# A change to a kernel

A Trainium2 kernel in raw Bass. Each change is traced through the code before it is run; then its result is given, and at the end why.

## The inputs

The reference program's inputs, by name, type and shape:

~~~text
x: float32 [4, 512, 512]
ctx_2048: float32 [4, 64, 512]
mask_BxSxS2_ff0: float32 [4, 512, 64]
g_xattn: float32 [2]
g_ffn: float32 [2]
L0_xattn_wq: float32 [512, 2048]
L0_xattn_wk: float32 [512, 512]
L0_xattn_wv: float32 [512, 512]
L0_xattn_wo: float32 [2048, 512]
L0_xattn_wk_ctx: float32 [512, 512]
L0_xattn_wv_ctx: float32 [512, 512]
L0_xattn_q_norm_w: float32 [128]
L0_xattn_k_norm_w: float32 [128]
L0_ffn_gate_w: float32 [16, 512]
L0_ffn_w_gate: float32 [16, 512, 352]
L0_ffn_w_up: float32 [16, 512, 352]
L0_ffn_w_down: float32 [16, 352, 512]
L0_ffn_sw_gate: float32 [512, 704]
L0_ffn_sw_up: float32 [512, 704]
L0_ffn_sw_down: float32 [704, 512]
L1_xattn_wq: float32 [512, 512]
L1_xattn_bq: float32 [512]
L1_xattn_wk: float32 [512, 512]
L1_xattn_bk: float32 [512]
L1_xattn_wv: float32 [512, 512]
L1_xattn_bv: float32 [512]
L1_xattn_wo: float32 [512, 512]
L1_xattn_bo: float32 [512]
L1_ffn_w1: float32 [2048, 512]
L1_ffn_g1: float32 [512]
L1_ffn_w2: float32 [2048, 512]
L1_ffn_g2: float32 [512]
L1_ffn_w3: float32 [512, 2048]
L1_ffn_g3: float32 [2048]
~~~

## The kernel

This version passes the check below. Parts that the changes do not touch are left out, as marked.

~~~python
from contextlib import ExitStack
import numpy as np
import concourse.bass as bass
from concourse import mybir
F32 = mybir.dt.float32
F32R = mybir.dt.float32r
BF16 = mybir.dt.bfloat16
F16 = mybir.dt.float16
I32 = mybir.dt.int32
ALU = mybir.AluOpType
ACT = mybir.ActivationFunctionType
AX = mybir.AxisListType
P = 128
B = 4
L = 512
D = 512
KD = D // P
NT = B * L // P
BT = L // P
T = 64
HD = 128
KVH = 4
GH = 4
KEYS = T + L
E = 16
TOPK = 4
I = 352
IS = 704
CAP = 256
# ... lines 30 to 42 left out
        self.eng, self.sem, self.before, self.count = eng, sem, 0, 0
    def base(self, before):
        self.before, self.count = before, 0
# ... lines 46 to 50 left out
class Scope:
    def __init__(self, nc, ctx, stage):
        self.nc, self.ctx, self.stage, self.sems = nc, ctx, stage, []
# ... lines 54 to 57 left out
    def sb(self, name, shape, dt=F32):
        return self.ctx.enter_context(self.nc.sbuf_tensor(f"{self.stage}_{name}", shape, dt))
    def ps(self, name, shape, dt=F32):
        return self.ctx.enter_context(self.nc.psum_tensor(f"{self.stage}_{name}", shape, dt))
    def sem(self, name):
        self.sems.append(self.nc.alloc_semaphore(f"{self.stage}_{name}"))
        return self.sems[-1]
def hold(eng):
    eng.nop(nofuse=True)
def mm3(pe, out, lhs_hi, lhs_lo, rhs_hi, rhs_lo, first, last):
    pe.matmul(out, lhs_hi, rhs_lo, start=first, stop=False)
    pe.matmul(out, lhs_lo, rhs_hi, start=False, stop=False)
    return pe.matmul(out, lhs_hi, rhs_hi, start=False, stop=last)
def attention0_stage(nc, x, ident, tri, gates, xT, xh, xl, next_weights, next_loaded, xn_dram, x_in, ctx_in, wq_in, wk_in, wv_in, wo_in, wkc_in, wvc_in, qw_in, kw_in, g_xattn, g_ffn,
# ... lines 72 to 170 left out
    with ExitStack() as ctx:
        s_ = Scope(nc, ctx, "a0")
        raw = s_.sb("raw", [P, KD, 512])
# ... lines 174 to 199 left out
        ssc, msc, src = (s_.sb(n, [P, 2, KVH]) for n in ("ssc", "msc", "src"))
# ... lines 201 to 220 left out
        TR = s_.ps("TR", [P, 2, 512])
# ... lines 222 to 250 left out
        SPLIT = KEYS // 2
        def pair(t, h):
            at = 0 if keys(t) <= 512 else 512 - SPLIT
            return S[:, 2 * (h % 2):2 * (h % 2) + 2].rearrange("p a n -> p (a n)")[:, at:at + keys(t)]
        def tok(t):
# ... lines 256 to 258 left out
        def rows(kt):
            return T if kt == 0 else P
        with nc.Block() as block:
            @block.sync
            def _(sp):
                def load_pair(g, dst, first_in, second_in, sem):
                    for a, src in enumerate((first_in, second_in)):
                        sp.dma_start(dst[:, :, a], src[:, bass.ds(g * HD, HD)].rearrange("(k p) n -> p k n", p=P)).then_inc(sem, 16)
                def load_q(g):
                    sp.dma_start(raw[:], wq_in[:, bass.ds(g * GH * HD, GH * HD)].rearrange("(k p) n -> p k n", p=P)).then_inc(raw_loaded, 16)
                def load_o(g):
                    sp.dma_start(raw[:], wo_in[bass.ds(g * GH * HD, GH * HD), :].rearrange("(k p) n -> p k n", p=P)).then_inc(raw_loaded, 16)
# ... lines 271 to 292 left out
                sp.dma_start(ident[:], consts["ident"]).then_inc(ident_loaded, 16)
# ... lines 294 to 325 left out
                for s in range(SLOTS):
# ... lines 327 to 346 left out
                    for i in range(3):
# ... lines 348 to 352 left out
                        if (s, i) in TERNS:
                            n = TERNS[s, i]
                            sp.wait_ge(piece_used, PIECES + n + 1)
                            store_tern(n)
# ... lines 357 to 365 stand in the diff
                        sp.wait_ge(total_stored, 16)
                        sp.dma_start(pw[:, 0, 0:3 * P], total_dram.rearrange("p j -> (p j)").partition_broadcast(P)).then_inc(total_loaded, 16)
                        sp.wait_ge(mean_ready, 1)
                        load_piece(PIECES)
# ... lines 370 to 379 left out
            def _(act):
                act.wait_ge(ident_loaded, 16)
                act.activation(ident_b[:], ident[:], ACT.Copy).then_inc(half_ready, 1)
                def do(name, i, s, m):
                    if name == "z":
                        act.wait_ge(ctx_turned, i + 1)
                        act.activation(ctxT[i], TR[:, TR_USE["Z", i, 0][0]].rearrange("p (k t) -> p k t", k=KD),
                                       ACT.Copy).then_inc(ctx_copied, 1)
                    if name == "r" and s < SLOTS and row(s, 5, i) is not None:
                        t = row(s, 5, i)
                        act.wait_ge(xn_turned, t + 1)
                        act.activation(xT[:, :, tok(t)], TR[:, TR_USE["R", t, 0][0]].rearrange("p (k t) -> p k t", k=KD),
                                       ACT.Copy).then_inc(xT_ready, 1)
                    if name == "u" and (s == BEGIN or s % PERIOD == PERIOD - 3):
                        t = 0 if s == BEGIN else s + 3
                        if live(t, 0):
                            act.wait_ge(wkv_loaded, 32 * (t // PERIOD + 1))
                            until(act, kv_full, tile, t - 1, m)
                            act.activation(wkvh[:], wkv.rearrange("p k a n -> p k (a n)"), ACT.Copy).then_inc(kvh_ready, 1)
# ... lines 399 to 403 left out
                    if name == "h":
                        act.wait_ge(ck_turned, i + 1)
                        act.activation(kcT[:, i], TR[:, TR_USE["H", i, 0][0]].rearrange("p (h n) -> p h n", h=KVH), ACT.Copy).then_inc(ck_copied, 1)
                    if name == "d":
                        act.wait_ge(cv_full, i + 1)
                        act.activation(vc[:, i], A[:, A_USE["G", i, 0][0]], ACT.Copy).then_inc(cv_copied, 1)
# ... lines 410 to 412 left out
                    if name == "L" and s == SLOTS:
                        act.wait_ge(xT_ready, PERIOD + BT)
                        for k in (0, 2):
                            act.activation(xh[:, k:k + 2], xT[:, k:k + 2, 0:L], ACT.Copy).then_inc(xh_ready, 1)
                    if name == "w" and (s == BEGIN or s % PERIOD in (1, PERIOD - 2)):
                        part = 1 if s % PERIOD == 1 else 0
                        t = 0 if s == BEGIN else s + (2, -1)[part]
                        if live(t, 0):
                            until(act, raw_loaded, loads(part), t, m)
                            until(act, (q_full, wo_full)[part], (tile, opened)[part], t - 1, m)
                            for k in range(KD):
                                act.activation(whi[:, part, k], raw[:, k], ACT.Copy).then_inc(whi_ready, 1)
# ... lines 425 to 428 left out
                    if name == "x" and live(s, 3):
# ... lines 430 to 433 left out
                        act.activation(xch[:, t % 2], xT[:, :, tok(t)], ACT.Copy).then_inc(xhi_ready, 1)
# ... lines 435 to 446 left out
                    if name == "g" and live(s, -1):
                        t = s - 1
                        until(act, p_turned, turn(i), t, m)
                        act.activation(pT[0:rows(i), i % 2], TR[0:rows(i), TR_USE["P", t, i][0]], ACT.Copy).then_inc(pT_ready, 1)
                    if name == "o" and live(s, -1):
                        t = s - 1
                        until(act, o_full, tile, t, m)
                        act.activation(oth[:], A[:, A_USE["V", t, 0][0]], ACT.Copy).then_inc(o_hi, 1)
                    if name == "k" and live(s, 1):
                        t = s + 1
                        until(act, k_turned, tile, t, m)
                        act.activation(kT[:, par(t), key_cols(t)], TR[:, TR_USE["K", t, 0][0], 0:P], ACT.Copy).then_inc(kT_ready, 1)
                    if name == "t" and live(s, 1):
                        t = s + 1
                        until(act, q_turned, tile, t, m)
                        act.activation(qT[:, t % 2], TR[:, TR_USE["T", t, 0][0]], ACT.Copy).then_inc(qT_ready, 1)
                    if name == "v" and live(s, 2):
# ... lines 464 to 468 left out
                        act.activation(vf[:, par(t), 1 + t % BT], bank[:, HD:2 * HD], ACT.Copy).then_inc(kv_act, 1)
# ... lines 470 to 478 left out
            def _(ve):
                ve.memset(mhalf[:], -0.5).then_inc(tab_ready, 1)
                ve.memset(heps[:], HD * 1e-6).then_inc(tab_ready, 1)
                def do(name, i, s, m):
# ... lines 483 to 494 left out
                    if name == "X" and row(s, 5, i) is not None:
# ... lines 496 to 502 left out
                        ve.tensor_scalar(xn[:, u], x[:, t % PERIOD], mv[:, u, 0:1], rstd[:, u:u + 1], ALU.subtract, ALU.mult).then_inc(xn_ready, 1)
                    if name == "r":
# ... lines 505 to 507 left out
                        ve.tensor_copy(xT[:, :, tok(t)], S[:, i].rearrange("p (k t) -> p k t", k=KD)).then_inc(xT_ready, 1)
                    if name == "L" and s == SLOTS + 1:
                        for n, k in enumerate((0, 2)):
                            ve.wait_ge(xh_ready, n + 1)
                            ve.tensor_tensor(xl[:, k:k + 2], xT[:, k:k + 2, 0:L], xh[:, k:k + 2].bitcast(F32), ALU.subtract).then_inc(xl_ready, 1)
# ... lines 513 to 516 left out
                    if name == "u":
                        ve.wait_ge(kvh_ready, 1)
                        ve.tensor_tensor(wkvl[:], wkv.rearrange("p k a n -> p k (a n)"), wkvh[:].bitcast(F32), ALU.subtract).then_inc(kvl_ready, 1)
# ... lines 520 to 550 left out
                    if name == "j" and (s, i) in TERNS:
# ... lines 552 to 559 left out
                        ve.scalar_tensor_tensor(tern[:, u], pw[:, u], thr[:, j:j + 1], below, ALU.is_gt, ALU.subtract).then_inc(piece_used, 1)
# ... lines 561 to 600 left out
            def _(pool):
                pool.wait_ge(tab_ready, 2)
                def do(name, i, s, m):
# ... lines 604 to 607 left out
                    if name == "w" and (s == BEGIN or s % PERIOD in (1, PERIOD - 2)):
                        part = 1 if s % PERIOD == 1 else 0
                        t = 0 if s == BEGIN else s + (2, -1)[part]
                        if live(t, 0):
                            for k in range(KD):
                                until(pool, whi_ready, chunk(part, k), t, m)
                                pool.tensor_tensor(wlo[:, part, k], raw[:, k], whi[:, part, k].bitcast(F32),
                                                   ALU.subtract).then_inc(wlo_ready, 1)
                    if name == "x" and live(s, 3):
                        t = s + 3
                        until(pool, xhi_ready, tile, t, m)
                        pool.tensor_tensor(xcl[:, t % 2], xT[:, :, tok(t)], xch[:, t % 2].bitcast(F32), ALU.subtract).then_inc(xlo_ready, 1)
# ... lines 620 to 636 left out
                    if name == "u" and s % PERIOD == PERIOD - 3:
                        t = s + 3
                        if live(t, 0):
                            pool.wait_ge(kvh_ready, t // PERIOD + 1)
                            pool.tensor_tensor(wkvl[:], wkv.rearrange("p k a n -> p k (a n)"), wkvh[:].bitcast(F32), ALU.subtract).then_inc(kvl_ready, 1)
                    if name == "c":
# ... lines 643 to 645 left out
                        pool.tensor_tensor(src[:, i], msc[:, i], mhalf[:, 0:KVH], ALU.pow).then_inc(ck_rs, 1)
                        pool.wait_ge(ck_done, i + 1)
                        pool.wait_ge(ck_rs, i + 1)
                        pool.tensor_tensor(kc[:, i], kc[:, i], src[:, i].unsqueeze(2).broadcast_to([P, KVH, HD]), ALU.mult).then_inc(ck_ready, 1)
                walk(pool, POOL_ORDER, do)
            @block.tensor
            def _(pe):
# ... lines 653 to 665 left out
                        sem, count = {"P": (pT_ready, turn(before[2])), "T": (qT_ready, tile), "K": (kT_ready, tile),
                                      "Z": (ctx_copied, tile), "R": (xT_ready, tile), "H": (ck_copied, tile)}[before[0]]
                        until(pe, sem, count, before[1], m)
                    return TR[:, bank]
                def do(name, i, s, m):
# ... lines 671 to 711 left out
                    if name == "S":
# ... lines 713 to 720 left out
                        pieces = [(0, nk)] if nk <= 512 else [(0, SPLIT), (SPLIT, nk)]
# ... lines 722 to 724 left out
                    if name == "W":
# ... lines 726 to 730 left out
                        bank, hq = A[:, A_USE["W", t, 0][0]], slice(i * P, (i + 1) * P)
                        last = mm3(pe, bank, oth[:, hq], otl[:, hq], whi[:, 1, i], wlo[:, 1, i], i == 0, i == GH - 1)
                        if i == GH - 1:
                            last.then_inc(wo_full, 1)
                    if name == "k":
# ... lines 736 to 741 left out
                        for k in (2 * i, 2 * i + 1):
                            last = mm3(pe, bank, xch[:, t % 2, k], xcl[:, t % 2, k], wkvh[:, k], wkvl[:, k], k == 0, k == KD - 1)
                        if i == 1:
                            last.then_inc(kv_full, 1)
                    if name == "q":
# ... lines 747 to 750 left out
                        last = mm3(pe, A[:, A_USE["q", t, 0][0]], xch[:, t % 2, i], xcl[:, t % 2, i], whi[:, 0, i], wlo[:, 0, i],
# ... lines 752 to 754 left out
                    if name == "P":
# ... lines 756 to 761 left out
                        for h in range(GH):
                            last = pe.transpose(bank[:, h * P:(h + 1) * P], pr[t % 2][:, h, c0:c0 + P], ident[:])
                        last.then_inc(p_turned, 1)
                    if name == "V":
# ... lines 766 to 771 left out
                        r, nkt = slice(0, rows(i)), t % BT + 2
# ... lines 773 to 775 left out
                    if name == "K":
                        until(pe, q_ready, tile, t, m)
                        bank = bank_of_TR("K", t, 0, s, m)
                        pe.transpose(bank[:, 0:P], qa[:, t % 2, GH], ident[:]).then_inc(k_turned, 1)
                    if name == "T":
                        until(pe, q_ready, tile, t, m)
                        bank = bank_of_TR("T", t, 0, s, m)
                        for h in range(GH):
                            last = pe.transpose(bank[:, h * P:(h + 1) * P], qa[:, t % 2, h], ident[:])
                        last.then_inc(q_turned, 1)
                walk(pe, PE_ORDER, do)
def ffn0_front_stage(nc, x, ident, tri, gates, xT, xh, xl, w_loaded, gate_in, consts, sd_in, ex_raw, ex_loaded, ex_weights,
                     xn_dram, y_dram, y_stored, ids, slot_weight, xg, gathered):
    IT = [P] * 5 + [IS - 5 * P]
# ... lines 790 to 795 stand in the diff
    ES = E * NS
    PARTS = 5
# ... lines 798 to 805 stand in the diff
        dl = s.sb("dl", [R0, NI, D], F32R)
        midh, midl = (s.sb(q, [P, NI, L], F32R) for q in ("midh", "midl"))
        raw = [xT[:, :, L + z * IS:L + (z + 1) * IS] for z in range(2)]
        sil, mid = (s.sb(q, [P, 2, L]) for q in ("sil", "mid"))
        gw = sil[0:E, 0]
        parts_raw = sil[:, 1, 0:NT * TOPK * PARTS]
# ... lines 812 to 835 left out
        choice = [[xT[:, 2 * u + z, 0:NT * ES * PARTS // 4].bitcast(BF16).rearrange("p (t s v) -> p t s v", t=NT // 2, s=ES)
                   for z in range(2)] for u in range(2)]
        GB = s.ps("GB", [P, 2, 512])
        UB = s.ps("UB", [P, 2, 512])
        DN = s.ps("DN", [P, 2, 512])
        LG = s.ps("LG", [P, 512])
# ... lines 842 to 848 stand in the diff
        x_hi, x_lo, gu_full, silu_done, mid_done, mid_hi, mid_lo, dn_full, x_done = (s.sem(q) for q in (
            "x_hi", "x_lo", "gu_full", "silu_done", "mid_done", "mid_hi", "mid_lo", "dn_full", "x_done"))
        centred, exp_done, mask_ready, rank_ready, rows_ready, found_ready, ids_ready = (s.sem(q) for q in (
            "centred", "exp_done", "mask_ready", "rank_ready", "rows_ready", "found_ready", "ids_ready"))
        flat = lambda t: t[:].rearrange("p t e -> p (t e)")
# ... lines 854 to 860 stand in the diff
                sp.dma_start(gw, gate_in).then_inc(gw_loaded, 16)
                sp.dma_start(numbers[:], consts["numbers"].partition_broadcast(P)).then_inc(r_loaded, 16)
# ... lines 863 to 869 stand in the diff
                def store_norm(i):
                    sp.wait_ge(xn_ready, i - BT + 1)
                    sp.dma_start(xn_dram[i * P:(i + 1) * P, :], ring[:, i % RING]).then_inc(stored[i % RING], 16)
                for i in range(BT, NT):
                    store_norm(i)
                for i in range(NT):
                    if i == NT - BT:
                        sp.wait_ge(gu_full, NI * B)
# ... lines 878 to 895 left out
            def _(pe):
                def turn(i):
                    pe.wait_ge(xn_ready, i - BT + 1)
                    if i >= BT + 2:
                        pe.wait_ge(copied, i - BT - 1)
                    for k in range(KD):
                        last = pe.transpose(DN[:, i % 2, k * P:(k + 1) * P], ring[:, i % RING, k * P:(k + 1) * P], ident[:])
                    last.then_inc(turned, 1)
                def logits(i):
                    if i >= BT:
                        pe.wait_ge(copied, i - BT + 1)
                    for k in range(KD):
# ... lines 908 to 925 stand in the diff
                    if n >= 2:
                        pe.wait_ge(x_done, n - 1)
                    tok = slice(i * P, (i + 1) * P)
# ... lines 929 to 939 stand in the diff
                    for t in range(NT - 1):
                        later = NT - 1 - t
                        last = pe.matmul(R[:, (t + 1) * E:NE].rearrange("p (t e) -> p t e", e=E), ones_b[:],
                                         mask_b[:, t:t + 1].broadcast_to([P, later, E]), start=False, stop=later == 1)
                    last.then_inc(rank_ready, 1)
                def collect(j):
                    pe.wait_ge(rows_ready, j + 1)
                    for t in range(NT):
                        last = pe.matmul(R[:, NE:NE + ES * PARTS], at_slot[:, j % 2, t],
# ... lines 949 to 964 stand in the diff
                                turn(i)
                            for i in late(t - 2) if t > 1 else ():
                                logits(i)
                        if b == 2 and t in (2, 4):
                            collect(t // 2 - 1)
# ... lines 970 to 981 stand in the diff
            def _(act):
                def copy(i):
                    act.wait_ge(turned, i - BT + 1)
                    if i == BT:
                        act.wait_ge(w_lo, 2 * KD)
                    act.activation(xT[:, :, i * P:(i + 1) * P], DN[:, i % 2].rearrange("p (k t) -> p k t", k=KD),
                                   ACT.Copy).then_inc(copied, 1)
# ... lines 989 to 998 stand in the diff
                        if b == 0 and t > 0:
# ... lines 1000 to 1018 stand in the diff
                        act.wait_ge(copied, NT - BT)
                        act.wait_ge(centred, 1)
                        act.activation(flat(pm), flat(lg), ACT.Exp).then_inc(exp_done, 1)
# ... lines 1022 to 1024 left out
            def _(ve):
# ... lines 1026 to 1038 left out
                def norm_rows(i):
                    ve.wait_ge(rstd_ready, i - BT + 1)
                    if i >= BT + RING:
                        ve.wait_ge(turned, i - BT - RING + 1)
# ... lines 1043 to 1051 stand in the diff
                    ve.tensor_tensor(dl[q, r], rawd[q, r], dh[q, r].bitcast(F32), ALU.subtract).then_inc(d_lo, 1)
                def split_x(b):
                    ve.wait_ge(x_hi, b)
                    ve.tensor_tensor(xl[:], xT[:, :, b * L:(b + 1) * L], xh[:].bitcast(F32), ALU.subtract).then_inc(x_lo, 1)
# ... lines 1056 to 1064 stand in the diff
                def route_centre():
                    for r in range(RING):
                        ve.wait_ge(stored[r], 16 * (NT - BT) // RING)
                    ve.wait_ge(turned, NT - BT)
# ... lines 1069 to 1072 left out
                    ve.tensor_tensor(lg[:], lg[:], spread(red), ALU.subtract).then_inc(centred, 1)
# ... lines 1074 to 1097 left out
                def route_positions():
                    step(ve.tensor_tensor_scan(flat(pos), ones[:], flat(mask), 0.0, ALU.mult, ALU.add))
                    step(ve.tensor_tensor(pos[:], pos[:], mask[:], ALU.subtract))
                    ve.wait_ge(r_loaded, 48)
                    step(ve.tensor_tensor(pos[:], pos[:], toff.unsqueeze(2).broadcast_to([P, NT, E]), ALU.subtract))
                def route_slots():
                    ve.wait_ge(rank_ready, 1)
                    step(ve.tensor_copy(flat(rank), R[:, 0:NE]))
# ... lines 1106 to 1109 left out
                    step(ve.scalar_tensor_tensor(flat(part), flat(part), NOWHERE, flat(valid), ALU.subtract, ALU.mult))
# ... lines 1111 to 1119 left out
                def route_parts():
                    for v in range(2, PARTS):
                        src = at_weight if v == 2 else rest
                        step(ve.tensor_copy(parts[:, :, :, v], src[:]))
                        if v + 1 < PARTS:
                            step(ve.tensor_tensor(rest[:], src[:], parts[:, :, :, v], ALU.subtract))
                def route_partition(j):
                    if j >= 2:
                        ve.wait_ge(found_ready, j - 1)
                    c.link(ve.tensor_tensor(at_slot[:, j % 2], slots_of.unsqueeze(1).broadcast_to([P, NT, P]),
                                            at_part[:, j].unsqueeze(2).broadcast_to([P, NT, P]), ALU.is_equal))
                def route_rows(j):
                    step(ve.tensor_tensor(at_expert[:], halves_of.unsqueeze(1).broadcast_to([P, NT, ES]),
                                          at_half[:, j].unsqueeze(2).broadcast_to([P, NT, ES]), ALU.is_equal))
                    for z in range(2):
                        ts = slice(z * NT // 2, (z + 1) * NT // 2)
                        c.link(ve.tensor_tensor(choice[j % 2][z], at_expert[:, ts].unsqueeze(3).broadcast_to([P, NT // 2, ES, PARTS]),
                                                parts[:, j, ts].unsqueeze(2).broadcast_to([P, NT // 2, ES, PARTS]), ALU.mult))
                    c.order()
                    ve.sem_inc(rows_ready, 1)
                def route_table():
                    ve.wait_ge(found_ready, TOPK)
                    step(ve.tensor_copy(found[:].rearrange("p s v -> p (s v)"), R[:, NE:NE + ES * PARTS]))
# ... lines 1143 to 1149 left out
                    ve.tensor_copy(ids[:], number[:]).then_inc(ids_ready, 1)
                ve.memset(mhalf[:], -0.5).then_inc(half_ready, 1)
                for j in range(2):
                    for k in range(KD):
# ... lines 1154 to 1159 stand in the diff
                            for i in late(t):
                                norm_sums(i)
                            for i in late(t):
                                norm_rows(i)
                        if (b, t) == (0, 0):
                            ve.wait_ge(r_loaded, 48)
                            ve.wait_ge(gw_turned, 1)
# ... lines 1167 to 1171 left out
                            ve.sem_inc(parts_taken, 1)
# ... lines 1173 to 1182 left out
                            if t == 5:
                                route_positions()
                        if b == 2:
                            if t in (0, 1, 3):
# ... lines 1187 to 1201 stand in the diff
                            route_slots()
                        if b == 1:
                            route_choice(i)
                        if (b, i) == (1, BT - 1):
# ... lines 1206 to 1208 left out
def expert_parts(side):
    gu = KD * I
    return (side[:, 0:gu].rearrange("p (k n) -> p k n", k=KD), side[:, gu:2 * gu].rearrange("p (k n) -> p k n", k=KD),
            side[:, 2 * gu:2 * gu + EXPERT_TILES * D].rearrange("p (k n) -> p k n", k=EXPERT_TILES))
def load_expert(sp, raw, loaded, e, wg_in, wu_in, wd_in):
    g, up, d = expert_parts(raw)
    for dst, src in ((g, wg_in), (up, wu_in)):
        sp.dma_start(dst, src[bass.ds(e, 1)].rearrange("o (k p) n -> p (o k) n", p=P)).then_inc(loaded, 16)
# ... lines 1217 to 1220 left out
def experts_stage(nc, ident, xn_dram, y_dram, y_stored, wg_in, wu_in, wd_in, raw, loaded, ids, slot_weight, xg, gathered, eo, added, load_next,
                  homes, attention, x, mean, at, gates, mask_in, att_loaded, x_loaded):
    IT = [(0, 128), (128, 128), (256, 96)]
    NI = len(IT)
    NS = CAP // P
    GU = KD * I
    FULL = 2 * GU + (NI - 1) * D
    TAIL = IT[-1][1]
    NW = 3
    with ExitStack() as ctx:
        s = Scope(nc, ctx, "e")
        whi, wlo, xgh, xgl, sil, midh, midl = homes["sbuf"]
        TR, GUP, MID, DN = homes["psum"]
        mid = MID[:, :, 0:CAP]
# ... lines 1235 to 1239 left out
        kvT = raw[:, 0, 0:2 * KD * D].rearrange("p (w k n) -> p w k n", w=2, k=KD)
        ones, nbig = raw[:, 0, 2 * KD * D:2 * KD * D + P], raw[:, 0, 2 * KD * D + P:2 * KD * D + P + 1]
        wi = raw[:, 1, 0:2 * KD * D].rearrange("p (w o n) -> p w o n", w=2, o=KD)
# ... lines 1243 to 1250 left out
        *w_loaded, ctx_loaded, bias_loaded = att_loaded
# ... lines 1252 to 1258 left out
        gu_full, silu_done, mid_done, mid_hi, mid_lo = (s.sem(q) for q in ("gu_full", "silu_done", "mid_done", "mid_hi", "mid_lo"))
        dn_full, dn_copied = s.sem("dn_full"), s.sem("dn_copied")
        def pieces(j):
            if j < 2:
                return [(slice(0, P), slice(j * GU, (j + 1) * GU))]
            return [(slice(0, P), slice(2 * GU, FULL)), (slice(0, TAIL), slice(FULL, FULL + D))]
        with nc.Block() as block:
            @block.sync
            def _(sp):
# ... lines 1268 to 1273 left out
                sp.wait_ge(dn_full, NS * E)
# ... lines 1275 to 1278 left out
                for b in range(B):
                    sp.dma_start(x[:, b * BT:(b + 1) * BT, :],
                                 y_dram[b * L:(b + 1) * L].rearrange("(t p) d -> p t d", p=P)).then_inc(x_loaded[b], 16)
                sp.wait_ge(mask_loaded, 16)
            @block.gpsimd
            def _(pool):
# ... lines 1285 to 1291 left out
                def split_lo(e):
                    for j in (1,) if e == 0 else range(2):
                        pool.wait_ge(whi_ready, NW * e + j + 1)
                        pool.wait_ge(gu_lo, 2 * e + j)
                        for q, cs in pieces(j):
                            pool.tensor_tensor(wlo[e % 2][q, cs], raw[q, e % 2, cs], whi[e % 2][q, cs].bitcast(F32),
                                               ALU.subtract).then_inc(gu_lo, 1)
# ... lines 1299 to 1315 left out
                pool.wait_ge(dn_full, NS * (E - 1))
# ... lines 1317 to 1319 left out
                for side in range(2):
                    pool.memset(vbd[side * T:(side + 1) * T, :, :, 2 * D1 + side], 1.0).then_inc(const_ready, 1)
                add(E - 1)
            @block.tensor
            def _(pe):
# ... lines 1325 to 1337 left out
                def att_turn(n):
                    if n == 0:
                        pe.wait_ge(ctx_loaded, 16)
                    if n in (2, 2 + KD):
                        pe.wait_ge(w_loaded[n // (2 + KD)], 16)
# ... lines 1343 to 1347 left out
                def keys(o):
                    if o == 0:
                        for n in (3, 5):
                            wait_copy(n)
                        pe.wait_ge(mid_done, NI * E)
# ... lines 1353 to 1374 left out
                for e in range(E):
                    u = e % 2
                    gh, uh, dh = expert_parts(whi[u])
                    gl, ul, dl = expert_parts(wlo[u])
                    pe.wait_ge(x_lo, e + 1)
                    for t, (i0, rows) in enumerate(IT):
                        n = NI * e + t
                        if n >= 2:
                            pe.wait_ge(mid_done, n - 1)
                        for side, (wh, wl) in enumerate(((gh, gl), (uh, ul))):
                            if t == 0:
                                pe.wait_ge(gu_lo, 2 * e + side + 1)
# ... lines 1387 to 1396 left out
                    for t in range(NS):
                        if e >= 1:
                            pe.wait_ge(dn_copied, NS * (e - 1) + t + 1)
                        for k, (i0, rows) in enumerate(IT):
                            if t == 0:
                                pe.wait_ge(mid_lo, NI * e + k + 1)
                            tok = slice(t * P, (t + 1) * P)
# ... lines 1404 to 1497 left out
            def _(ve):
                def split_x(e):
                    ve.wait_ge(x_hi, e + 1)
                    for t in range(NS):
                        tok = slice(t * P, (t + 1) * P)
# ... lines 1503 to 1534 left out
                def values(t):
# ... lines 1536 to 1538 left out
                    for half in range(2):
                        src = vs[half * T:(half + 1) * T, t].rearrange("p (j s d) -> p j s d", s=2, d=D1)
# ... lines 1541 to 1604 left out
def attention1_ffn1_homes(nc, kept, right, sb):
    def at_right(name, shape, dt=F32):
        return right.enter_context(nc.sbuf_tensor(name, shape, dt, side="right"))
# ... lines 1608 to 1638 left out
def attention1_ffn1_stage(nc, x, x_loaded, ident, gates, wT, sq, bq, gsw, gbo, mask, kbd, vbd, g12, g3, w12T, w3T, at, out, prefetch, homes):
# ... lines 1640 to 1699 left out
    with ExitStack() as ctx:
# ... lines 1701 to 1730 left out
        with nc.Block() as block:
            @block.sync
            def _(sp):
                prefetch(sp, turned)
                out_rows = out.rearrange("b t d -> (b t) d")
# ... lines 1736 to 2138 left out
def build(nc, a, consts, out):
    with ExitStack() as ctx:
        def sb(scope, name, shape, dt=F32):
            return scope.enter_context(nc.sbuf_tensor(name, shape, dt))
        x = sb(ctx, "x_res", [P, NT, D])
        ident = sb(ctx, "ident_f32", [P, P])
        tri = sb(ctx, "tri_f32", [P, P])
        gates = sb(ctx, "gates", [P, 4])
        mean, at = sb(ctx, "mean", [P, 3]), sb(ctx, "at", [P, 3])
# ... lines 2148 to 2153 left out
        RAW, OUT = [P, 2, 2 * KD * I + EXPERT_TILES * D], [P, 2, CAP // P, D]
        with nc.sbuf_tensor("expert_out", OUT, F32, side="right") as eo, nc.sbuf_tensor("expert_raw", RAW, F32, side="right") as raw:
            pass
        rows = ctx.enter_context(ExitStack())
        xT = rows.enter_context(nc.sbuf_tensor("xT", [P, KD, B * L], F32, side="right"))
        xh, xl = (rows.enter_context(nc.sbuf_tensor(q, [P, KD, L], F32R, side="right")) for q in ("xh", "xl"))
# ... lines 2160 to 2169 left out
        with ExitStack() as layer:
# ... lines 2171 to 2192 left out
            bridge.enter_context(nc.sbuf_tensor("expert_out_kept", OUT, F32, side="right"))
            bridge.enter_context(nc.sbuf_tensor("expert_raw_kept", RAW, F32, side="right"))
            with ExitStack() as experts:
                HALVES, TURNED, MIDDLE = [P, 2 * KD * I + EXPERT_TILES * D], [P, 2, KD, CAP], [P, 2, EXPERT_TILES, CAP]
                pairs = [[sb(experts, f"e_w{half}{u}", HALVES, F32R) for half in ("hi", "lo")] for u in range(2)]
                xgh, xgl = (sb(experts, f"e_xg{half}", TURNED, F32R) for half in "hl")
                sil = sb(experts, "e_sil", [P, 2, CAP])
                midh, midl = (sb(experts, f"e_mid{half}", MIDDLE, F32R) for half in "hl")
                psum = [experts.enter_context(nc.psum_tensor(f"e_{q}", shape, F32)) for q, shape in (
# ... lines 2202 to 2214 left out
            w12T = [weights.enter_context(nc.sbuf_tensor(f"w12T{j}", [P, KD, F1], BF16, side="right")) for j in range(2)]
# ... lines 2216 to 2267 left out
~~~

## The check

Each version is built for the chip and then run in the instruction-level simulator with its race detector on. The run must end, and the outputs must be finite and agree with the reference within bounds. A version can fail by a data race, a semaphore race, a deadlock, NaN or inf, wrong values, a read of memory that it has not written, or a refusal by the build. The simulator fills memory that was never written with NaN and refuses most reads of bytes that still belong to an earlier tile.

## Change 1, to the kernel above

~~~diff
--- before.py
+++ after.py
@@ -357,9 +357,12 @@
                             load_piece(PIECES + n + 2)
                     if s == NEXT_WEIGHTS_SLOT:
                         sp.wait_ge(xlo_ready, s + 4)
-                        for j, src in enumerate(next_weights):
+                        for j, (src, pieces) in enumerate(zip(next_weights, ([(0, IS)], [(IS // P * P, IS), (0, IS // P * P)]))):
                             for k in range(KD):
-                                sp.dma_start(xT[:, k, L + j * IS:L + (j + 1) * IS], src[k * P:(k + 1) * P]).then_inc(next_loaded[j][k], 16)
+                                at = L + j * IS
+                                for lo, hi in pieces:
+                                    sp.dma_start(xT[:, k, at:at + hi - lo], src[k * P:(k + 1) * P, lo:hi]).then_inc(next_loaded[j][k], 16)
+                                    at += hi - lo
                     if s == TOTAL_SLOT:
                         sp.wait_ge(total_ready, 1)
                         sp.dma_start(total_dram, thr[:]).then_inc(total_stored, 16)
@@ -790,6 +793,9 @@
     AT = [sum(IT[:j]) for j in range(len(IT))]
     NI = len(IT)
     R0 = IT[0]
+    LAST = NI - 1
+    TAIL = IT[LAST]
+    UP = slice(TAIL, 2 * TAIL)
     NE = NT * E
     RING = 4
     NS = CAP // P
@@ -798,8 +804,7 @@
     NOWHERE = 999.0
     with ExitStack() as ctx:
         s = Scope(nc, ctx, "m")
-        gh, gl, uh, ul = (ctx.enter_context(nc.sbuf_tensor(f"m_{q}", [P, KD, IS], F32R, side="right"))
-                          for q in ("gh", "gl", "uh", "ul"))
+        guh, gul = (ctx.enter_context(nc.sbuf_tensor(f"m_{q}", [P, KD, 2 * IS], F32R, side="right")) for q in ("guh", "gul"))
         dh = s.sb("dh", [R0, NI, D], F32R)
         with ExitStack() as early:
             rawd = early.enter_context(nc.sbuf_tensor("m_landing", [R0, NI, D], F32))
@@ -842,7 +847,7 @@
         R = s.ps("R", [P, 512])
         d_loaded, gw_loaded, r_loaded = s.sem("d_loaded"), s.sem("gw_loaded"), s.sem("r_loaded")
         w_hi, w_lo, d_hi, d_lo = s.sem("w_hi"), s.sem("w_lo"), s.sem("d_hi"), s.sem("d_lo")
-        parts_taken = s.sem("parts_taken")
+        parts_taken, tail_hi, d_copied, clear_ready = s.sem("parts_taken"), s.sem("tail_hi"), s.sem("d_copied"), s.sem("clear_ready")
         half_ready, dve, var_ready, rstd_ready, xn_ready = (s.sem(q) for q in ("half_ready", "dve", "var_ready", "rstd_ready", "xn_ready"))
         stored = [s.sem(f"stored{r}") for r in range(RING)]
         turned, copied, gw_turned, gw_ready, lg_ready = (s.sem(q) for q in ("turned", "copied", "gw_turned", "gw_ready", "lg_ready"))
@@ -854,7 +859,11 @@
         def late(t):
             return (BT + 2 * t, BT + 2 * t + 1)
         def down_pieces():
-            return [(slice(0, R0), slice(0, 3)), (slice(0, R0), slice(3, NI - 1)), (slice(0, IT[-1]), slice(NI - 1, NI))]
+            return [(slice(0, R0), slice(0, 3)), (slice(0, R0), slice(3, LAST)), (slice(0, TAIL), slice(LAST, NI))]
+        def out_rows(t):
+            return slice(0, IT[t]) if t < LAST else UP
+        def side(j):
+            return slice(j * IS, (j + 1) * IS)
         with nc.Block() as block:
             @block.sync
             def _(sp):
@@ -863,7 +872,8 @@
                 sp.dma_start(spare[:], consts["spare"]).then_inc(r_loaded, 16)
                 sp.dma_start(parts_raw, consts["parts"]).then_inc(r_loaded, 16)
                 sp.dma_start(rawd[:, 0:NI - 1], sd_in[0:AT[-1]].rearrange("(k p) n -> p k n", p=R0)).then_inc(d_loaded, 16)
-                sp.dma_start(rawd[0:IT[-1], NI - 1], sd_in[AT[-1]:IS]).then_inc(d_loaded, 16)
+                for rows in (slice(0, TAIL), UP):
+                    sp.dma_start(rawd[rows, LAST], sd_in[AT[LAST]:IS]).then_inc(d_loaded, 16)
                 for t in range(NS):
                     for rows in (xn_dram, y_dram):
                         sp.dma_start(rows[(NT + t) * P:(NT + t + 1) * P, :], consts["pad"]).then_inc(y_stored, 16)
@@ -908,18 +918,30 @@
                         last = pe.matmul(LG[:, i * E:(i + 1) * E], xT[:, k, i * P:(i + 1) * P], gwT[:, k], start=k == 0, stop=k == KD - 1)
                     if i == NT - 1:
                         last.then_inc(lg_ready, 1)
+                def turn_gates():
+                    pe.wait_ge(gw_loaded, 16)
+                    for k in range(KD):
+                        last = pe.transpose(R[:, k * E:(k + 1) * E], gw[:, k * P:(k + 1) * P], ident[0:E, 0:E])
+                    last.then_inc(gw_turned, 1)
                 def gate_up(b, t):
                     n = NI * b + t
                     if t == 0 and b > 0:
                         pe.wait_ge(x_lo, b)
                     if n >= 2:
                         pe.wait_ge(mid_done, n - 1)
-                    cs = slice(AT[t], AT[t] + IT[t])
-                    for j, (bank, wh, wl) in enumerate(((GB, gh, gl), (UB, uh, ul))):
+                    if t == LAST:
+                        cs = slice(AT[t], AT[t] + P)
                         for k in range(KD):
-                            if n == 0:
-                                pe.wait_ge(w_lo, j * KD + k + 1)
-                            last = mm3(pe, bank[0:IT[t], t % 2], wh[:, k, cs], wl[:, k, cs], xh[:, k], xl[:, k], k == 0, k == KD - 1)
+                            last = mm3(pe, GB[:, t % 2], guh[:, k, cs], gul[:, k, cs], xh[:, k], xl[:, k], k == 0, k == KD - 1)
+                    else:
+                        for j, bank in enumerate((GB, UB)):
+                            cs = slice(AT[t] + j * (IS + TAIL), AT[t] + j * (IS + TAIL) + P)
+                            for k in range(KD):
+                                if n == 0:
+                                    pe.wait_ge(w_lo, j * KD + k + 1)
+                                last = mm3(pe, bank[:, t % 2], guh[:, k, cs], gul[:, k, cs], xh[:, k], xl[:, k], k == 0, k == KD - 1)
+                            if n == 0 and j == 0:
+                                turn_gates()
                     last.then_inc(gu_full, 1)
                 def down(b, i):
                     n = BT * b + i
@@ -929,11 +951,16 @@
                     for k in range(NI):
                         if i == 0:
                             pe.wait_ge(mid_lo, NI * b + k + 1)
+                        if i == 0 and k == LAST:
+                            pe.wait_ge(tail_hi, b + 1)
                         if n == 0 and k == 0:
                             pe.wait_ge(d_lo, len(down_pieces()))
-                        last = mm3(pe, DN[:, i % 2], midh[0:IT[k], k, tok], midl[0:IT[k], k, tok], dh[0:IT[k], k], dl[0:IT[k], k],
-                                   k == 0, k == NI - 1)
-                    last.then_inc(dn_full, 1)
+                            pe.wait_ge(d_copied, 1)
+                            pe.wait_ge(clear_ready, 1)
+                        if k < LAST:
+                            mm3(pe, DN[:, i % 2], midh[:, k, tok], midl[:, k, tok], dh[:, k], dl[:, k], k == 0, False)
+                    pe.matmul(DN[:, i % 2], midl[:, LAST, tok], dl[:, LAST], start=False, stop=False)
+                    pe.matmul(DN[:, i % 2], midh[:, LAST, tok], dl[:, LAST], start=False, stop=True).then_inc(dn_full, 1)
                 def ranks():
                     pe.wait_ge(mask_ready, 1)
                     pe.matmul(R[:, 0:NE], tri_b[:], flat(mask_b), start=True, stop=False)
@@ -949,16 +976,13 @@
                                          choice[j % 2][2 * t // NT][:, t % (NT // 2)].rearrange("p s v -> p (s v)"),
                                          start=j == 0 and t == 0, stop=j == TOPK - 1 and t == NT - 1)
                     last.then_inc(found_ready, 1)
-                pe.wait_ge(gw_loaded, 16)
-                for k in range(KD):
-                    last = pe.transpose(R[:, k * E:(k + 1) * E], gw[:, k * P:(k + 1) * P], ident[0:E, 0:E])
-                last.then_inc(gw_turned, 1)
                 for b in range(B):
                     for t in range(NI):
                         gate_up(b, t)
                         if (b, t) == (0, 0):
                             pe.wait_ge(gw_ready, 1)
-                            for i in range(BT):
+                        if b == 0 and t < 2:
+                            for i in (2 * t, 2 * t + 1):
                                 logits(i)
                         if b == 0:
                             for i in late(t - 1) if t > 0 else ():
@@ -970,12 +994,15 @@
                     if b == 0:
                         for i in late(NI - 1):
                             turn(i)
-                        for i in (*late(NI - 2), *late(NI - 1)):
+                        for i in late(NI - 2):
                             logits(i)
                     if b == 1:
                         ranks()
                     for i in range(BT):
                         down(b, i)
+                        if (b, i) == (0, 0):
+                            for r in late(NI - 1):
+                                logits(r)
                         if b == 2 and i in (0, 2):
                             collect(2 + i // 2)
             @block.scalar
@@ -989,10 +1016,10 @@
                 def split_x(b):
                     act.wait_ge(gu_full, NI * b)
                     act.activation(xh[:], xT[:, :, b * L:(b + 1) * L], ACT.Copy).then_inc(x_hi, 1)
-                for j, hi in enumerate((gh, uh)):
+                for j in range(2):
                     for k in range(KD):
-                        act.wait_ge(w_loaded[j][k], 16)
-                        act.activation(hi[:, k], raw[j][:, k], ACT.Copy).then_inc(w_hi, 1)
+                        act.wait_ge(w_loaded[j][k], 16 * (j + 1))
+                        act.activation(guh[:, k, side(j)], raw[j][:, k], ACT.Copy).then_inc(w_hi, 1)
                 for b in range(B):
                     for t in range(NI):
                         n = NI * b + t
@@ -1000,19 +1027,23 @@
                             for i in late(t - 1):
                                 copy(i)
                         if n == 1:
-                            act.wait_ge(d_loaded, 32)
+                            act.wait_ge(d_loaded, 48)
                             for q, r in down_pieces():
                                 act.activation(dh[q, r], rawd[q, r], ACT.Copy).then_inc(d_hi, 1)
+                            act.activation(dl[UP, LAST], rawd[UP, LAST], ACT.Copy).then_inc(d_copied, 1)
                         act.wait_ge(gu_full, n + 1)
                         if n >= 2:
                             act.wait_ge(mid_done, n - 1)
                         if n == 1:
                             act.wait_ge(parts_taken, 1)
-                        act.activation(sil[0:IT[t], t % 2], GB[0:IT[t], t % 2], ACT.Silu).then_inc(silu_done, 1)
+                        r = out_rows(t)
+                        act.activation(sil[r, t % 2], GB[0:IT[t], t % 2], ACT.Silu).then_inc(silu_done, 1)
                         if t == 0 and b > 0:
                             act.wait_ge(dn_full, BT * b)
                         act.wait_ge(mid_done, n + 1)
-                        act.activation(midh[0:IT[t], t], mid[0:IT[t], t % 2], ACT.Copy).then_inc(mid_hi, 1)
+                        act.activation(midh[r, t], mid[r, t % 2], ACT.Copy).then_inc(mid_hi, 1)
+                        if t == LAST:
+                            act.activation(midh[0:TAIL, t], mid[r, t % 2], ACT.Copy).then_inc(tail_hi, 1)
                     if b == 0:
                         for i in late(NI - 1):
                             copy(i)
@@ -1043,9 +1074,8 @@
                         ve.wait_ge(stored[i % RING], 16 * ((i - BT) // RING))
                     ve.tensor_scalar(ring[:, i % RING], x[:, i], mv[:, i % 2, 0:1], rstd[:, i % 2], ALU.subtract, ALU.mult).then_inc(xn_ready, 1)
                 def split_weight(j, k):
-                    hi, lo = ((gh, gl), (uh, ul))[j]
                     ve.wait_ge(w_hi, KD * j + k + 1)
-                    ve.tensor_tensor(lo[:, k], raw[j][:, k], hi[:, k].bitcast(F32), ALU.subtract).then_inc(w_lo, 1)
+                    ve.tensor_tensor(gul[:, k, side(j)], raw[j][:, k], guh[:, k, side(j)].bitcast(F32), ALU.subtract).then_inc(w_lo, 1)
                 def split_down(n):
                     q, r = down_pieces()[n]
                     ve.wait_ge(d_hi, n + 1)
@@ -1056,9 +1086,10 @@
                 def group(b, t):
                     n = NI * b + t
                     ve.wait_ge(silu_done, n + 1)
-                    ve.tensor_tensor(mid[0:IT[t], t % 2], UB[0:IT[t], t % 2], sil[0:IT[t], t % 2], ALU.mult).then_inc(mid_done, 1)
+                    r, up = out_rows(t), GB if t == LAST else UB
+                    ve.tensor_tensor(mid[r, t % 2], up[r, t % 2], sil[r, t % 2], ALU.mult).then_inc(mid_done, 1)
                     ve.wait_ge(mid_hi, n + 1)
-                    ve.tensor_tensor(midl[0:IT[t], t], mid[0:IT[t], t % 2], midh[0:IT[t], t].bitcast(F32), ALU.subtract).then_inc(mid_lo, 1)
+                    ve.tensor_tensor(midl[r, t], mid[r, t % 2], midh[r, t].bitcast(F32), ALU.subtract).then_inc(mid_lo, 1)
                 def add(n):
                     ve.wait_ge(dn_full, n + 1)
                     ve.scalar_tensor_tensor(x[:, n], DN[:, n % 2], gates[:, 1:2], x[:, n], ALU.mult, ALU.add).then_inc(x_done, 1)
@@ -1154,6 +1185,7 @@
                         split_weight(j, k)
                 ve.wait_ge(gw_turned, 1)
                 ve.tensor_copy(gwT[:], R[:, 0:KD * E].rearrange("p (k e) -> p k e", k=KD)).then_inc(gw_ready, 1)
+                ve.memset(midl[0:TAIL, LAST], 0.0).then_inc(clear_ready, 1)
                 for b in range(B):
                     for t in range(NI):
                         if b == 0:
@@ -1187,15 +1219,15 @@
                                 route_partition((t + 1) // 2)
                             if t in (0, 2, 4):
                                 route_rows(t // 2)
-                            if t == 5:
-                                route_partition(3)
-                                route_rows(3)
                     if b == 0:
                         route_centre()
                     if b + 1 < B:
                         split_x(b + 1)
                     for i in range(BT):
                         add(BT * b + i)
+                        if (b, i) == (2, 0):
+                            route_partition(3)
+                            route_rows(3)
                         if (b, i) == (0, 0):
                             route_probabilities()
                         if (b, i) == (1, 0):
~~~

### Trace

1. Hunks in order.
 - Attention `sp`: `next_weights[1]` lands in two pieces per k, source columns 640:704 first, then 0:640, both on `next_loaded[1][k]`.
 - FFN constants: `LAST`=5, `TAIL`=64, `UP`=64:128.
 - `gh, gl, uh, ul` become `guh, gul` [P,4,1408] F32R.
 - New semaphores `tail_hi`, `d_copied`, `clear_ready`; helpers `out_rows`, `side`.
 - `rawd[UP, LAST]` gets a second load of the down tail.
 - PE: `turn_gates` moves inside `gate_up(0,0)`. The LAST tile makes one 128-column product into `GB`. `down` ends in two K=128 matmuls. First-batch logits are split over t=0,1. `logits(14)` and `logits(15)` move behind `down(0,0)`.
 - ACT: waits of 16*(j+1) and of 48, a copy to `dl[UP, LAST]`, tail output at rows 64:128, and a second `midh` copy.
 - VectorE: tail on `UP`, memset of `midl[0:TAIL, LAST]`, and `route_partition(3)`/`route_rows(3)` moved behind add(8).

2. Do the weight layout and counts agree? For j=1, `at`=512+704=1216. Columns 640:704 go to 1216:1280 and columns 0:640 go to 1280:1920, inside 2048. In `guh` the gate holds 0:704, the up tail 704:768, and the rest of up 768:1408. Up tile t=0 reads 0+768 : 896, and t=4 reads 512+768=1280 : 1408. LAST reads 640:768, which is gate tail then up tail. Two DMAs give 32, and ACT waits `16 * (j + 1)` = 32, the full sum of both, so partial completions cannot pass it. SBUF use is 4×704×4×4 = 45056 bytes before and 2×4×1408×4 = 45056 after.

3. Is `gw` = `sil[0:E,0]` overwritten before the moved transposes? Silu n=0 waits `gu_full` 1, raised by a matmul behind `turn_gates`. The Trainium skill's TensorE page says matmuls complete in program order, and a transpose is one. VectorE finishes all eight `split_weight` calls before `ve.wait_ge(gw_turned, 1)`. PE needs only `w_lo` 1..4 before `turn_gates`, so no cycle forms. `gw_ready` follows.

4. Tail arithmetic. For n=5, `GB[0:64,1]` is gate and `GB[64:128,1]` is up. Silu writes `sil[64:128,1]`, and VectorE multiplies it with `GB[UP,1]`, one PSUM input, after `silu_done` 6. `midh` holds the high half in both row halves. `midl` holds 0 in rows 0:64 and the low half in 64:128. `dl` holds the W low half in 0:64 and the W high half in 64:128. `midl·dl` = lo·hi, and `midh·dl` = hi·lo + hi·hi. The three terms of `mm3` are all there.

5. Who writes `dl[UP, LAST]`? ACT does, after `d_loaded` 48 (three DMAs of 16). Line 806 allocates `dl` outside `early`, so it may occupy the bytes of `rawd`. Then the copy runs exactly in place, and no VectorE piece touches rows 64:128 of index 5. PE waits `d_lo` 3, `d_copied` 1 and `clear_ready` 1 before the first down matmul. Whether any alias in the omitted lines 812 to 835 lies over `midl` cannot be seen. The Trainium skill does not say whether a memset may write F32R; nothing printed shows a refusal.

6. Reuse of `mid[UP,1]`: the tail copy at n=5 reads it, and VectorE writes it at n=7 after `silu_done` 8. Before silu 7, ACT passes `dn_full` 4 at n=6, and PE raised that after `tail_hi` 1. Thus the copy precedes the write. The same `dn_full` wait protects `midh` and, through `mid_hi` 12, `midl[UP, LAST]`. `GB` bank 1 is rewritten at n=7 after `mid_done` 6.

7. The moved logits carry `pe.wait_ge(copied, i - BT + 1)`: 11 for i=14 and 12 for i=15. What else did these waits protect? `turn(i)` writes `DN[:, i % 2]`, ACT `copy(i)` reads that bank, and `down(0, i)` writes `DN[:, i % 2]`. In the old code logits(14) and logits(15) stood before `down(0,0)`, so both copies were complete by then.
 New PE order at the end of b=0:
 - turn(14): needs `copied` 9, writes `DN[:,0]`;
 - turn(15): needs `copied` 10, writes `DN[:,1]`;
 - logits(12) and logits(13): need `copied` 9 and 10;
 - down(0,0): starts a group in `DN[:,0]`.
 `copied` 10 covers copies 4 through 13 only.

8. Does another wait in `down(0,0)` cover copy(14)? With n=0, `if n >= 2: pe.wait_ge(x_done, n - 1)` is skipped. For k=0 the waits are `mid_lo` 1, `d_lo` 3, `d_copied` 1 and `clear_ready` 1, all from early work. The first matmul with start=True into `DN[:,0]` follows these. Even the later waits, `mid_lo` 6 and `tail_hi` 1, come from ACT or VectorE work on n=5. ACT issues copy(14) only after its t loop: tail silu, the two `midh` copies with `tail_hi`, then `for i in late(NI - 1): copy(i)`. So no semaphore edge leads from copy(14) to the down matmul. `copied` 11 is first awaited by logits(14), behind `down(0,0)`.

9. The overlap is also likely in time. PE can run k=0 to 4 of the down product while ACT still waits for `mid_done` 6. `DN[:,0]`, which should hold the turned tile 14, is then overwritten before copy(14), spoiling `xT` columns 1792:1920. Should they coincide instead, the bank is read by ScalarE and written by TensorE, the collision of the skill's PSUM page. `DN[:,1]` stays safe, since logits(15) awaits `copied` 12 before `down(0,1)`.

10. Remaining moves. logits(14) behind `down(0,0)` makes no cycle: copy(14) needs only `turned` 11, already issued, and down(0,2) is the first to need `x_done`. Partition 3 after add(8) needs `found_ready` 2, met by collect(1) at b=2, t=4. collect(3) stands behind down(2,2), which needs `x_done` 9, given before route_partition(3). Its `rows_ready` 4 then arrives without a circle.

11. Weighing: the tail packing and weight order hold. The fault is the unordered pair copy(14) reading `DN[:,0]` and down(0,0) writing it, missing on every schedule. Wrong routing and activations for tile 14 would follow, but the race detector should meet the pair first. A refusal of the F32R memset is a lesser possibility. The forecast is a data race on PSUM.

Verdict before the run: it fails with a data race (chance of passing: 4 in 100).

### Result

The version was refused by the build.

~~~text
AssertionError: memset: ap has dtype dt.float32r, which MEMSET cannot write (the compiler back end fails NEFF generation with NCC_IXCG864, an ISA check); memset a float32 bitcast of the access pattern instead, ap.bitcast(dt.float32), which fills it with the constant's float32 bits (a float32r matmul truncates the low 12 mantissa bits of whatever the tile holds)
  line 2296, in kernel: build(nc, aps, consts, out)
  line 2210, in build: ffn0_front_stage(nc, x, ident, tri, gates, xT, xh, xl, shared_loaded, a["L0_ffn_gate_w"], consts, a["L0_ffn_sw_down"], raw, loaded, weights, xn_dram, y_dram, y_stored, ids, slot_weight, xg, gathered)
  line 1055, in ffn0_front_stage: @block.vector
  line 1188, in _: ve.memset(midl[0:TAIL, LAST], 0.0).then_inc(clear_ready, 1)
~~~

## Trying a fix

The build stops at line 1188, `ve.memset(midl[0:TAIL, LAST], 0.0)`. `midl` is allocated as F32R, a dtype that MEMSET cannot write; step 5 left this open. The added clear set it off. The zeros are needed: the K=128 product `midl` by `dl` must contribute nothing from rows 0:64. So the repair writes the same bytes through a float32 bitcast; zero has the same bits. The other printed memsets are not on F32R tiles as far as their allocations are shown.

Behind it stands the race of steps 7 to 9: `down(0, 0)` overwrites `DN[:, 0]` with no wait for `copy(14)`, the 11th increment of `copied`. The moved logits took that wait away. It belongs before the first down matmul, as `NT - BT - 1` = 11, so the logits can stay where the change put them.

~~~diff
--- before.py
+++ after.py
@@ -958,4 +958,5 @@
                             pe.wait_ge(d_copied, 1)
                             pe.wait_ge(clear_ready, 1)
+                            pe.wait_ge(copied, NT - BT - 1)
                         if k < LAST:
                             mm3(pe, DN[:, i % 2], midh[:, k, tok], midl[:, k, tok], dh[:, k], dl[:, k], k == 0, False)
@@ -1186,5 +1187,5 @@
                 ve.wait_ge(gw_turned, 1)
                 ve.tensor_copy(gwT[:], R[:, 0:KD * E].rearrange("p (k e) -> p k e", k=KD)).then_inc(gw_ready, 1)
-                ve.memset(midl[0:TAIL, LAST], 0.0).then_inc(clear_ready, 1)
+                ve.memset(midl[0:TAIL, LAST].bitcast(F32), 0.0).then_inc(clear_ready, 1)
                 for b in range(B):
                     for t in range(NI):
~~~

The float32 view makes the memset legal and still clears rows 0:64. The new wait orders `copy(14)` before `down(0, 0)`, and `logits(15)` awaits `copied` 12 before `down(0, 1)`. No cycle follows: `copy(14)` needs `turned` 11, already issued, and tail work that needs no down product. What remains is an alias in left-out lines over `midl`, or `dl` not lying exactly on `rawd`; both look less likely than a pass. Chance of passing: 80 in 100.

The patched version passed the check.

The pass confirms that the float32 view is accepted and the whole version runs clean; it was not run on a chip. The patch cures the build fault. The two hunks were not run apart, so the race is shown by the printed waits, not by a run. `pe.wait_ge(copied, NT - BT - 1)` makes `down(0, 0)` wait for `copy(14)`, as the reuse of `DN[:, 0]` requires. Restoring `logits(14)` before `down(0, 0)` would also order them, but undo part of the change.

## Why change 1 failed

The deciding rule comes from the message alone: the build refuses a MEMSET whose output is float32r. It does so while the instruction is traced, so no order of events matters and nothing was simulated. Before the change `down` read only `midl[0:IT[k], k, tok]`, 64 rows for the last tile, so those products needed no zeros and `midl` no memset.

On a chip. The build refuses this version, so no program exists and nothing reaches a chip.

The trace in hindsight. Step 11 went wrong. Step 5 had raised the right question and left it open: `midl` is F32R, the memset takes that access pattern directly, and that no printed line shows a refusal does not make the write legal. The other new writes of float32r tiles are by `activation` and `tensor_tensor`, which say nothing about memset. Step 11 ranked the refusal as lesser and expected the race detector to meet the pair first, though a refusal by the build comes before any race can be met.

The race of steps 7 to 9 follows from the printed waits, but no run showed it: the failing version was never simulated, and the patched version mends both faults at once. Whether the detector would have reported it stays open.

To carry over. When a change adds a memset, look up the dtype of its access pattern: float32r is refused by the build, and such a tile can be filled through a float32 bitcast. Settle a doubt about operand legality before forecasting a race, since a refusal, if there is one, comes first.
